# Moving the key and value projections of time mixing from plain fp32 matmuls to three-term hi/lo f32r products, with staged weights and borrowed activation buffers

A Trainium2 kernel in raw Bass, reviewed for correctness before it was run.

## The reference

~~~python
import numpy as np
import jax
import jax.numpy as jnp
def _softmax(x, axis=-1):
    return jax.nn.softmax(x, axis=axis)
def _gelu(x):
    return jax.nn.gelu(x, approximate=True)
def _silu(x):
    return jax.nn.silu(x)
def _sigmoid(x):
    return jax.nn.sigmoid(x)
def _layernorm(x, axis=-1, eps=1e-05):
    m = jnp.mean(x, axis=axis, keepdims=True)
    v = jnp.var(x, axis=axis, keepdims=True)
    return (x - m) / jnp.sqrt(v + eps)
def _scatter_add(tgt, idx, src, axis=0):
    return tgt.at[idx].add(src)
def _segment_sum(src, seg, n):
    return jax.ops.segment_sum(src, seg, n)
kernel_name = 'mk_macaron_d1_jaxref_r8_e4ce5d'
def setup_inputs(seed: int=0):
    np.random.seed(seed)
    _w = jnp.asarray
    def _L0_attn_setup():
        import jax, jax.numpy as jnp
        import numpy as np
        import math
        H = 256
        B = 4
        T = 256
        LAYERS = 24
        INDEX = 3
        EPS = 1e-05
        def _layer_norm(x, g, b):
            m = jnp.mean(x, axis=-1, keepdims=True)
            v = jnp.mean((x - m) ** 2, axis=-1, keepdims=True)
            return (x - m) * jax.lax.rsqrt(v + EPS) * g + b
        def _time_shift(x):
            return jnp.pad(x, ((0, 0), (1, 0), (0, 0)))[:, :-1, :]
        def _wkv_run(k, v, tm_first, tm_decay):
            C = k.shape[-1]
            aa = jnp.zeros((C,), k.dtype)
            bb = jnp.zeros((C,), k.dtype)
            pp = jnp.full((C,), -1e+38, k.dtype)
            ww = tm_first + k
            p = jnp.maximum(pp, ww)
            e1 = jnp.exp(pp - p)
            e2 = jnp.exp(ww - p)
            a = e1 * aa + e2 * v
            b = e1 * bb + e2
            return a / b
        key = jax.random.key(seed)
        ks = jax.random.split(key, 9)
        i = jnp.arange(H, dtype=jnp.float32)
        r01 = INDEX / (LAYERS - 1)
        r1pz = 1.0 - INDEX / LAYERS
        tm_decay = -5.0 + 8.0 * (i / (H - 1)) ** (0.7 + 1.3 * r01)
        zigzag = ((jnp.arange(H) + 1) % 3 - 1).astype(jnp.float32) * 0.5
        tm_first = jnp.float32(math.log(0.3)) + zigzag
        xr = i / H
        tm_mk = (xr ** r1pz)[None, None, :]
        tm_mv = tm_mk + 0.3 * r01
        tm_mr = (xr ** (0.5 * r1pz))[None, None, :]
        cm_mk = (xr ** r1pz)[None, None, :]
        cm_mr = (xr ** r1pz)[None, None, :]
        s = 1.0 / math.sqrt(H)
        s4 = 1.0 / math.sqrt(4 * H)
        Wk = jax.random.normal(ks[0], (H, H), jnp.float32) * s
        Wv = jax.random.normal(ks[1], (H, H), jnp.float32) * s
        Wr = jax.random.normal(ks[2], (H, H), jnp.float32) * s
        Wo = jax.random.normal(ks[3], (H, H), jnp.float32) * s
        Wkey = jax.random.normal(ks[4], (4 * H, H), jnp.float32) * s
        Wval = jax.random.normal(ks[5], (H, 4 * H), jnp.float32) * s4
        Wcr = jax.random.normal(ks[6], (H, H), jnp.float32) * s
        x = jax.random.normal(ks[7], (B, T, H), jnp.float32)
        return {'x': x, 'ln1_g': jnp.ones((H,), jnp.float32), 'ln1_b': jnp.zeros((H,), jnp.float32), 'ln2_g': jnp.ones((H,), jnp.float32), 'ln2_b': jnp.zeros((H,), jnp.float32), 'tm_decay': tm_decay, 'tm_first': tm_first, 'tm_mk': tm_mk, 'tm_mv': tm_mv, 'tm_mr': tm_mr, 'Wk': Wk, 'Wv': Wv, 'Wr': Wr, 'Wo': Wo, 'cm_mk': cm_mk, 'cm_mr': cm_mr, 'Wkey': Wkey, 'Wval': Wval, 'Wcr': Wcr}
    _L0_attn_in = _L0_attn_setup()
    def _L0_ffn_setup():
        import jax, jax.numpy as jnp
        import numpy as np
        B, S, H, I, E, NS, TOPK = (2, 128, 256, 176, 8, 1, 2)
        SCALE = 1.0
        key = jax.random.key(seed)
        ks = jax.random.split(key, 8)
        init = lambda k, shp: jax.random.normal(k, shp, dtype=jnp.float32) * 0.02
        return dict(x=jax.random.normal(ks[0], (B, S, H), dtype=jnp.float32), router_w=init(ks[1], (E, H)), shared_gate=init(ks[2], (I, H)), shared_up=init(ks[3], (I, H)), shared_down=init(ks[4], (H, I)), w_gate=init(ks[5], (E, I, H)), w_up=init(ks[6], (E, I, H)), w_down=init(ks[7], (E, H, I)))
    _L0_ffn_in = _L0_ffn_setup()
    _d = {'L0_attn_x': _L0_attn_in['x'], 'L0_attn_ln1_g': _L0_attn_in['ln1_g'], 'L0_attn_ln1_b': _L0_attn_in['ln1_b'], 'L0_attn_ln2_g': _L0_attn_in['ln2_g'], 'L0_attn_ln2_b': _L0_attn_in['ln2_b'], 'L0_attn_tm_decay': _L0_attn_in['tm_decay'], 'L0_attn_tm_first': _L0_attn_in['tm_first'], 'L0_attn_tm_mk': _L0_attn_in['tm_mk'], 'L0_attn_tm_mv': _L0_attn_in['tm_mv'], 'L0_attn_tm_mr': _L0_attn_in['tm_mr'], 'L0_attn_Wk': _L0_attn_in['Wk'], 'L0_attn_Wv': _L0_attn_in['Wv'], 'L0_attn_Wr': _L0_attn_in['Wr'], 'L0_attn_Wo': _L0_attn_in['Wo'], 'L0_attn_cm_mk': _L0_attn_in['cm_mk'], 'L0_attn_cm_mr': _L0_attn_in['cm_mr'], 'L0_attn_Wkey': _L0_attn_in['Wkey'], 'L0_attn_Wval': _L0_attn_in['Wval'], 'L0_attn_Wcr': _L0_attn_in['Wcr'], 'L0_ffn_router_w': _L0_ffn_in['router_w'], 'L0_ffn_shared_gate': _L0_ffn_in['shared_gate'], 'L0_ffn_shared_up': _L0_ffn_in['shared_up'], 'L0_ffn_shared_down': _L0_ffn_in['shared_down'], 'L0_ffn_w_gate': _L0_ffn_in['w_gate'], 'L0_ffn_w_up': _L0_ffn_in['w_up'], 'L0_ffn_w_down': _L0_ffn_in['w_down']}
    _x0 = _d['L0_attn_x']
    _d['L0_attn_x'] = jax.random.normal(jax.random.fold_in(jax.random.key(seed), 1), (2, 512, 256), dtype=_x0.dtype)
    del _x0
    return _d
def reference(L0_attn_x, L0_attn_ln1_g, L0_attn_ln1_b, L0_attn_ln2_g, L0_attn_ln2_b, L0_attn_tm_decay, L0_attn_tm_first, L0_attn_tm_mk, L0_attn_tm_mv, L0_attn_tm_mr, L0_attn_Wk, L0_attn_Wv, L0_attn_Wr, L0_attn_Wo, L0_attn_cm_mk, L0_attn_cm_mr, L0_attn_Wkey, L0_attn_Wval, L0_attn_Wcr, L0_ffn_router_w, L0_ffn_shared_gate, L0_ffn_shared_up, L0_ffn_shared_down, L0_ffn_w_gate, L0_ffn_w_up, L0_ffn_w_down):
    def _L0_attn_ref(x, ln1_g, ln1_b, ln2_g, ln2_b, tm_decay, tm_first, tm_mk, tm_mv, tm_mr, Wk, Wv, Wr, Wo, cm_mk, cm_mr, Wkey, Wval, Wcr):
        import jax, jax.numpy as jnp
        import numpy as np
        import math
        H = 256
        B = 4
        T = 256
        LAYERS = 24
        INDEX = 3
        EPS = 1e-05
        def _layer_norm(x, g, b):
            m = jnp.mean(x, axis=-1, keepdims=True)
            v = jnp.mean((x - m) ** 2, axis=-1, keepdims=True)
            return (x - m) * jax.lax.rsqrt(v + EPS) * g + b
        def _time_shift(x):
            return jnp.pad(x, ((0, 0), (1, 0), (0, 0)))[:, :-1, :]
        def _wkv_run(k, v, tm_first, tm_decay):
            C = k.shape[-1]
            aa = jnp.zeros((C,), k.dtype)
            bb = jnp.zeros((C,), k.dtype)
            pp = jnp.full((C,), -1e+38, k.dtype)
            ww = tm_first + k
            p = jnp.maximum(pp, ww)
            e1 = jnp.exp(pp - p)
            e2 = jnp.exp(ww - p)
            a = e1 * aa + e2 * v
            b = e1 * bb + e2
            return a / b
        h = _layer_norm(x, ln1_g, ln1_b)
        hh = _time_shift(h)
        k = (h * tm_mk + hh * (1 - tm_mk)) @ Wk.T
        v = (h * tm_mv + hh * (1 - tm_mv)) @ Wv.T
        r = (h * tm_mr + hh * (1 - tm_mr)) @ Wr.T
        wkv = _wkv_run(k, v, tm_first, tm_decay)
        x = x + jax.nn.sigmoid(r) * wkv @ Wo.T
        h = _layer_norm(x, ln2_g, ln2_b)
        hh = _time_shift(h)
        kk = (h * cm_mk + hh * (1 - cm_mk)) @ Wkey.T
        kv = jax.nn.silu(kk) @ Wval.T
        sr = jax.nn.sigmoid((h * cm_mr + hh * (1 - cm_mr)) @ Wcr.T)
        x = x + sr * kv
        return x
    def _L0_ffn_ref(x, router_w, shared_gate, shared_up, shared_down, w_gate, w_up, w_down):
        import jax, jax.numpy as jnp
        import numpy as np
        B, S, H, I, E, NS, TOPK = (2, 128, 256, 176, 8, 1, 2)
        SCALE = 1.0
        Bs, Ss, Hs = x.shape
        flat = x.reshape(-1, Hs)
        N = flat.shape[0]
        g = flat @ shared_gate.T
        u = flat @ shared_up.T
        shared_out = jax.nn.sigmoid(g) * u @ shared_down.T
        logits = flat @ router_w.T
        weights = jax.nn.softmax(logits, axis=-1)
        top_w, top_idx = jax.lax.top_k(weights, TOPK)
        top_w = top_w * SCALE
        comb = jnp.zeros_like(weights).at[jnp.arange(N)[:, None], top_idx].add(top_w)
        xb = flat.astype(jnp.bfloat16)
        wg = w_gate.astype(jnp.bfloat16)
        wu = w_up.astype(jnp.bfloat16)
        wd = w_down.astype(jnp.bfloat16)
        ge = jnp.einsum('nh,eih->nei', xb, wg)
        ue = jnp.einsum('nh,eih->nei', xb, wu)
        he = jax.nn.sigmoid(ge) * ue
        de = jnp.einsum('nei,ehi->neh', he, wd)
        routed = (comb.astype(jnp.bfloat16)[:, :, None] * de).astype(jnp.float32).sum(axis=1)
        return x + shared_out.reshape(Bs, Ss, Hs) + routed.reshape(Bs, Ss, Hs)
    x = L0_attn_x
    x = x + 0.5 * _L0_ffn_ref(_layernorm(x, axis=-1), L0_ffn_router_w, L0_ffn_shared_gate, L0_ffn_shared_up, L0_ffn_shared_down, L0_ffn_w_gate, L0_ffn_w_up, L0_ffn_w_down)
    x = x + _L0_attn_ref(_layernorm(x, axis=-1), L0_attn_ln1_g, L0_attn_ln1_b, L0_attn_ln2_g, L0_attn_ln2_b, L0_attn_tm_decay, L0_attn_tm_first, L0_attn_tm_mk, L0_attn_tm_mv, L0_attn_tm_mr, L0_attn_Wk, L0_attn_Wv, L0_attn_Wr, L0_attn_Wo, L0_attn_cm_mk, L0_attn_cm_mr, L0_attn_Wkey, L0_attn_Wval, L0_attn_Wcr)
    x = x + 0.5 * _L0_ffn_ref(_layernorm(x, axis=-1), L0_ffn_router_w, L0_ffn_shared_gate, L0_ffn_shared_up, L0_ffn_shared_down, L0_ffn_w_gate, L0_ffn_w_up, L0_ffn_w_down)
    return x
_drawn_inputs = setup_inputs
def setup_inputs(seed=0):
    import zlib
    import numpy as np
    out = dict(_drawn_inputs(seed))
    spreads = {'L0_attn_ln1_g': (1.0, 0.2),
     'L0_attn_ln1_b': (0.0, 0.354),
     'L0_attn_ln2_g': (1.0, 0.6),
     'L0_attn_ln2_b': (0.0, 0.614)}
    factors = {'L0_attn_cm_mr': 2.764,
     'L0_ffn_router_w': 8.0,
     'L0_ffn_shared_gate': 8.0,
     'L0_ffn_shared_up': 2.68,
     'L0_ffn_shared_down': 2.672,
     'L0_ffn_w_gate': 8.0,
     'L0_ffn_w_up': 8.0,
     'L0_ffn_w_down': 8.0}
    for name, (base, spread) in spreads.items():
        noise = np.random.default_rng([zlib.crc32(name.encode()), seed]).standard_normal(out[name].shape)
        drawn = base * np.exp(spread * noise) if base else spread * noise
        out[name] = jnp.asarray(drawn.astype(out[name].dtype))
    for name, factor in factors.items():
        out[name] = (out[name] * factor).astype(out[name].dtype)
    return out
~~~

## The kernel before

This version passed the check below.

Parts that the change does not touch are left out, as marked.

~~~python
from contextlib import ExitStack
import concourse.bass as bass
import numpy as np
from concourse import mybir
B, S, H = 2, 512, 256
E, I, TOPK = 8, 176, 2
FF = 4 * H
P = 128
T = S // P
KH = H // P
EC = E * I // P
SC = 3
TAIL = I - P
HALF = P // 2
ROUTER_AT = TAIL
QUAD = 32
QUAD_AT = ROUTER_AT // QUAD * QUAD
MC = FF // P
SLOTS = 4
ROWS = 6
LN_OF_PASS = [0, 1, 6, 7]
LN_OF_MIX = [2, 4]
LN_OF_CHAN = [3, 5]
BLOCK_OF_LN = [0, 1, 0, 0, 1, 1, 0, 1]
EPS = 1e-5
NO_HISTORY = -1e38
TINY = 1.1754944e-38
G1, B1, G2, B2, FIRST, MIX_R, MIX_K, MIX_V, CMIX_K, CMIX_R = range(10)
NVEC = 10
# ... lines 30 to 50 left out
RING = ring_steps()
STEP = {step: n for n, step in enumerate(RING)}
ACT_READS = {"shared": 1, "expert": 1, "r": 2, "k": 0, "v": 0, "key": 2}
DVE_READS = {"shared": 1, "expert": 1, "r": 0, "k": 2, "v": 2, "key": 2}
# ... lines 55 to 58 left out
def macaron_kernel(nc, x_d, expert_gu_d, expert_down_d, shared_gu_d, shared_down_d,
                   rkv_d, wo_d, cr_d, key_d, val_d, vec_d, ident_d, tie_d, out_d):
    f32, f32r, bf16 = mybir.dt.float32, mybir.dt.float32r, mybir.dt.bfloat16
    ALU, ACT, AX = mybir.AluOpType, mybir.ActivationFunctionType, mybir.AxisListType
    ctx = ExitStack()
    with ctx:
        def sb(name, shape, dt=f32):
            return ctx.enter_context(nc.sbuf_tensor(name, shape, dt))
        def sem(name):
            return ctx.enter_context(nc.semaphore(name))
        expert_gu = sb("expert_gu", [P, EC, 2, KH, P], bf16)
        expert_down = sb("expert_down", [P, EC, H], bf16)
        shared_gu_hi = sb("shared_gu_hi", [P, SC, KH, P], f32r)
        shared_gu_lo = sb("shared_gu_lo", [P, SC, KH, P], f32r)
        shared_down_hi = sb("shared_down_hi", [P, 2, H], f32r)
        shared_down_lo = sb("shared_down_lo", [P, 2, H], f32r)
        rkv_w = sb("rkv_w", [P, 3, KH, H])
        wo_w = sb("wo_w", [P, KH, H])
        cr_w = sb("cr_w", [P, KH, H])
        key_hi = sb("key_hi", [P, KH, FF], f32r)
        key_lo = sb("key_lo", [P, KH, FF], f32r)
        val_hi = sb("val_hi", [P, MC, H], f32r)
        val_lo = sb("val_lo", [P, MC, H], f32r)
        vec = sb("vec", [P, NVEC, KH])
        first_rel = sb("first_rel", [P, KH])
        ident = sb("ident", [P, P])
        ident_bf = sb("ident_bf", [P, P], bf16)
        tie = sb("tie", [P, E, E])
        minus_half = sb("minus_half", [P, T])
        X = sb("X", [P, B, T, H])
# ... lines 89 to 121 left out
        silu_lo = sb("silu_lo", [P, SLOTS, S], f32r)
        key_stage = mixed[:, 0:2, :, :].rearrange("p a k s -> p (a k s)")
        val_stage = mixed[:, 1:3, :, :].rearrange("p a k s -> p (a k s)")
        shared_gu = sig_r[:].rearrange("p k s -> p (k s)")[:, 0:SC * KH * P]
        cr_in = e2_inv
        logitsT = delta[:, 0, :]
        sig_f = cr_in
        shared_down = e2[:, 0, 0:2 * H]
        shared_tail = [silu_hi[:, 2 * b, :] for b in range(B)]
        shared_main_hi = [silu_hi[:, 2 * b + 1, :] for b in range(B)]
        shared_main_lo = [silu_lo[:, 2 * b + 1, :] for b in range(B)]
        key_in = e2
        sig_cr = inner[:, 3:7, :].rearrange("p c s -> p (c s)").bitcast(f32).rearrange("p (t h) -> p t h", h=H)
        sig_key = inner[:, EC - 4:EC, :].rearrange("p c s -> p (c s)").bitcast(f32).rearrange("p (n s) -> p n s", s=S)
        rwkv = ww_rel
        bank = [ctx.enter_context(nc.psum_tensor(f"bank{n}", [P, S], f32)) for n in range(8)]
        OUT, TR = 4, 6
        def comb_all(j, c):
            return comb_rows[:, (j * EC + c) % ROWS, :]
        def ring_bank(n, side):
            return bank[2 * side + n % 2]
        def tok(n, t):
            return bank[n + t // 2][:, (t % 2) * H:(t % 2 + 1) * H]
        def pair_of(buf, q):
            return buf[:, 2 * q:2 * q + 2, :].rearrange("p t h -> p (t h)")
        x0_loaded = [sem(f"x0_loaded{h}") for h in range(2)]
        x1_loaded = sem("x1_loaded")
        ident_loaded = sem("ident_loaded")
        consts_loaded = sem("consts_loaded")
        shared_loaded = sem("shared_loaded")
        shared_down_loaded = sem("shared_down_loaded")
        GROUPS = [(0, 2), (2, 5), (5, 8), (8, 11)]
        gu_loaded = [sem(f"gu_loaded{n}") for n in range(len(GROUPS))]
        down_loaded = sem("down_loaded")
        rkv_loaded = sem("rkv_loaded")
        wo_loaded = sem("wo_loaded")
        cr_loaded = sem("cr_loaded")
        key_loaded = sem("key_loaded")
        val_loaded = sem("val_loaded")
        stored = sem("stored")
        consts_ready = sem("consts_ready")
        shared_lo_ready = sem("shared_lo_ready")
        bn_done = sem("bn_done")
        aggr_done = sem("aggr_done")
        var_ready = sem("var_ready")
        normed_ready = sem("normed_ready")
        actT_lo_ready = sem("actT_lo_ready")
        offset_ready = sem("offset_ready")
        max_ready = sem("max_ready")
        shift_ready = sem("shift_ready")
        soft_step = sem("soft_step")
        comb_ready = sem("comb_ready")
        dve_read_ring = sem("dve_read_ring")
        own_residual_ready = sem("own_residual_ready")
        inner_ready = sem("inner_ready")
        shared_inner_lo_ready = sem("shared_inner_lo_ready")
        ffn_done = sem("ffn_done")
        delta_ready = sem("delta_ready")
        mixed_ready = sem("mixed_ready")
        key_in_ready = sem("key_in_ready")
        cr_in_ready = sem("cr_in_ready")
        key_in_lo_ready = sem("key_in_lo_ready")
        rwkv_ready = sem("rwkv_ready")
        silu_lo_ready = sem("silu_lo_ready")
        x2_ready = sem("x2_ready")
        y_ready = sem("y_ready")
        n2_ready = sem("n2_ready")
        shared_hi_ready = sem("shared_hi_ready")
        actT_bf_ready = sem("actT_bf_ready")
        actT_copied = sem("actT_copied")
        hT_copied = sem("hT_copied")
        exp_ready = sem("exp_ready")
        combT_ready = sem("combT_ready")
        act_read_ring = sem("act_read_ring")
        e2_ready = sem("e2_ready")
        key_in_hi_ready = sem("key_in_hi_ready")
        sig_cr_ready = sem("sig_cr_ready")
        shared_down_hi_ready = sem("shared_down_hi_ready")
        shared_inner_hi_ready = sem("shared_inner_hi_ready")
        key_w_hi_ready = sem("key_w_hi_ready")
        val_hi_ready = sem("val_hi_ready")
        silu_hi_ready = sem("silu_hi_ready")
        half_ready = sem("half_ready")
        rstd_ready = sem("rstd_ready")
        inner_rstd_ready = sem("inner_rstd_ready")
        halved = sem("halved")
        half_residual_ready = sem("half_residual_ready")
        bcast_first = sem("bcast_first")
        bcast_ready = sem("bcast_ready")
        key_w_lo_ready = sem("key_w_lo_ready")
        gain_ready = sem("gain_ready")
        shared_down_lo_ready = sem("shared_down_lo_ready")
        val_lo_ready = sem("val_lo_ready")
        x12_ready = sem("x12_ready")
        chan_done = sem("chan_done")
        transposed = sem("transposed")
        logits_made = sem("logits_made")
        combT_made = sem("combT_made")
        ring_filled = sem("ring_filled")
        down_made = sem("down_made")
        wo_made = sem("wo_made")
        cr_made = sem("cr_made")
        val_step = sem("val_step")
        val_made = sem("val_made")
        block = ctx.enter_context(nc.Block())
        def x_half(b, h):
            return x_d[b].rearrange("(t p) h -> p t h", p=P)[:, 2 * h:2 * h + 2, :]
        @block.sync
        def _(sp):
            for h in range(2):
                sp.dma_start(X[:, 0, 2 * h:2 * h + 2, :], x_half(0, h)).then_inc(x0_loaded[h], 16)
            sp.dma_start(ident[:, :], ident_d).then_inc(ident_loaded, 16)
            sp.dma_start(shared_gu, shared_gu_d).then_inc(shared_loaded, 16)
            sp.dma_start(shared_down, shared_down_d).then_inc(shared_down_loaded, 16)
            sp.dma_start(X[:, 1, :, :], x_d[1].rearrange("(t p) h -> p t h", p=P)).then_inc(x1_loaded, 16)
            sp.dma_start(vec[:, :, :], vec_d).then_inc(consts_loaded, 16)
            sp.dma_start(tie[:, :, :], tie_d).then_inc(consts_loaded, 16)
            sp.wait_ge(gu_loaded[1], 16)
            sp.dma_start(key_stage, key_d).then_inc(key_loaded, 16)
            sp.wait_ge(down_loaded, 16)
            sp.wait_ge(key_w_lo_ready, 4)
            sp.dma_start(val_stage, val_d).then_inc(val_loaded, 16)
            sp.dma_start(rkv_w[:, :, :, :], rkv_d).then_inc(rkv_loaded, 16)
            sp.dma_start(wo_w[:, :, :], wo_d).then_inc(wo_loaded, 16)
            sp.dma_start(cr_w[:, :, :], cr_d).then_inc(cr_loaded, 16)
            for b in range(B):
                for q in range(2):
                    sp.wait_ge(ffn_done, 2 * (2 + b) + q + 1)
                    sp.dma_start(out_d[b].rearrange("(t p) h -> p t h", p=P)[:, 2 * q:2 * q + 2, :],
                                 X1[:, b, 2 * q:2 * q + 2, :]).then_inc(stored, 16)
            sp.wait_ge(stored, 16 * 2 * B)
        @block.gpsimd
        def _(pool):
            g = nc.gpsimd
            def inv_std(q, halves=range(2)):
                for h in halves:
                    tiles = slice(2 * h, 2 * h + 2)
                    pool.wait_ge(var_ready, 2 * q + h + 1)
                    g.tensor_tensor(rstd[:, q, 0, tiles], var_eps[:, q, 0, tiles], minus_half[:, tiles],
                                    ALU.pow).then_inc(rstd_ready, 1)
# ... lines 262 to 264 left out
            def half_residual(j):
                b = j % 2
                for h in range(2):
                    pool.wait_ge(normed_ready, T * LN_OF_PASS[j] + 2 * h + 2)
                    g.tensor_tensor(pair_of(X1[:, b], h), pair_of(normed[:, b], h),
                                    minus_half[:, 0:1].broadcast_to([P, 2 * H]), ALU.mult).then_inc(halved, 1)
                    pool.wait_ge(halved, 2 * (j - 1) + h + 1)
                    g.tensor_tensor(pair_of(X[:, b], h), pair_of(X[:, b], h), pair_of(X1[:, b], h),
                                    ALU.subtract).then_inc(half_residual_ready, 1)
            firsts = [0]
            def broadcast_comb(j, lo, hi, norms):
                pool.wait_ge(combT_ready, j + 1)
                pool.wait_ge(rstd_ready, 2 * norms)
                if j == 1:
                    pool.wait_ge(key_w_lo_ready, 4)
                if (j, lo) == (1, 8):
                    pool.wait_ge(gain_ready, KH)
                if j == 2:
                    pool.wait_ge(x12_ready, B)
                for c in range(lo, hi):
                    if j * EC + c >= ROWS:
                        pool.wait_ge(inner_ready, j * EC + c - ROWS + 1)
                    low, rows, high = expert_rows(c)
                    def row(e):
                        return combT[32 * (e % 4):32 * (e % 4) + 1, e // 4, :]
                    if high is not None:
                        g.partition_broadcast(comb_all(j, c), row(high)).then_inc(bcast_first, 1)
                        firsts[0] += 1
                        pool.wait_ge(bcast_first, firsts[0])
                        g.partition_broadcast(comb_all(j, c)[0:rows, :], row(low),
                                              channels=rows).then_inc(bcast_ready, 1)
                    else:
                        g.partition_broadcast(comb_all(j, c), row(low)).then_inc(bcast_ready, 1)
                    pool.wait_ge(bcast_ready, j * EC + c + 1)
            def split_key_weights():
                kh, kl = (w[:, :, :].rearrange("p k m -> p (k m)") for w in (key_hi, key_lo))
                for n in range(4):
                    cols = slice(n * S, (n + 1) * S)
                    pool.wait_ge(key_w_hi_ready, n + 1)
                    g.tensor_tensor(kl[:, cols], key_stage[:, cols], kh[:, cols].bitcast(f32),
                                    ALU.subtract).then_inc(key_w_lo_ready, 1)
            def split_value_weights():
                pool.wait_ge(val_hi_ready, 1)
                vh, vl = (w[:, :, :].rearrange("p m h -> p (m h)") for w in (val_hi, val_lo))
                for n in range(4):
                    cols = slice(n * S, (n + 1) * S)
                    g.tensor_tensor(vl[:, cols], val_stage[:, cols], vh[:, cols].bitcast(f32),
                                    ALU.subtract).then_inc(val_lo_ready, 1)
            def split_shared(j, s):
                if s == 0 and j == 1:
                    pool.wait_ge(inner_rstd_ready, 1)
                if s == 0 and j == 2:
                    pool.wait_ge(rstd_ready, 2 * LN_OF_PASS[3] + 1)
                pool.wait_ge(shared_inner_hi_ready, 2 * j + s + 1)
                rows = slice(HALF, P) if s == 0 else slice(0, P)
                hi = (shared_main_hi if s else shared_tail)[j % 2][rows, :]
                lo = (shared_main_lo if s else shared_tail)[j % 2][rows, :]
                g.tensor_tensor(lo, sig_f[rows, s, :], hi.bitcast(f32), ALU.subtract).then_inc(shared_inner_lo_ready, 1)
                if s == 0:
                    pool.wait_ge(shared_inner_lo_ready, 2 * j + 1)
            def r_over_b(b):
                for k in range(KH):
                    pool.wait_ge(e2_ready, 4 * b + 2 * k + 2)
                    g.tensor_tensor(e2_inv[:, k, :], e2_inv[:, k, :], sig_r[:, k, :], ALU.mult).then_inc(gain_ready, 1)
            def add_x1(b):
                pool.wait_ge(normed_ready, T * (LN_OF_CHAN[b] + 1))
                g.tensor_tensor(X2[:, b], X1[:, b], X2[:, b], ALU.add).then_inc(x12_ready, 1)
            def add_channel_mix(b):
                for q in range(2):
                    pool.wait_ge(y_ready, 2 * b + q + 1)
                    pool.wait_ge(x12_ready, b + 1)
                    g.tensor_tensor(pair_of(X[:, b], q), pair_of(sig_cr, q), pair_of(X2[:, b], q),
                                    ALU.add).then_inc(chan_done, 1)
            g.memset(minus_half[:, :], -0.5).then_inc(half_ready, 1)
            for n, (lo, hi) in enumerate(GROUPS):
                g.dma_start(expert_gu[:, lo:hi].rearrange("p c g k m -> p (c g k m)"),
                            expert_gu_d[:, lo:hi].rearrange("p c g k m -> p (c g k m)")).then_inc(gu_loaded[n], 16)
                if n == 2:
                    pool.wait_ge(half_ready, 1)
                    inv_std(0)
            g.dma_start(expert_down[:, :, :], expert_down_d).then_inc(down_loaded, 16)
            inv_std(1)
            pool.wait_ge(shared_down_hi_ready, 1)
            g.tensor_tensor(shared_down_lo[:].rearrange("p s h -> p (s h)"), shared_down,
                            shared_down_hi[:].rearrange("p s h -> p (s h)").bitcast(f32),
                            ALU.subtract).then_inc(shared_down_lo_ready, 1)
            split_key_weights()
            broadcast_comb(0, 0, EC, norms=2)
            split_value_weights()
            inv_std(2)
            for s in range(2):
                split_shared(1, s)
            broadcast_comb(1, 0, 8, norms=3)
            r_over_b(0)
            broadcast_comb(1, 8, EC, norms=3)
            half_residual(1)
            inv_std(3)
            inv_std(4)
            add_x1(0)
            r_over_b(1)
            inv_std(5)
            add_channel_mix(0)
            inv_std(6)
            add_x1(1)
            add_channel_mix(1)
# ... lines 370 to 377 left out
        def _(act):
            a = nc.scalar.activation
            def filled(n, side):
                act.wait_ge(ring_filled, 2 * n + side + 1)
            def copy_actT(j):
                for k in range(KH):
                    act.wait_ge(transposed, KH * LN_OF_PASS[j] + k + 1)
                    a(actT_bf[:, j % 2, k, :], bank[TR + k][:, :], ACT.Copy).then_inc(actT_bf_ready, 1)
                for k in range(KH):
                    a(actT_hi[:, j % 2, k, :], bank[TR + k][:, :], ACT.Copy).then_inc(actT_copied, 1)
            def copy_hi(j, k):
                act.wait_ge(transposed, KH * LN_OF_PASS[j] + k + 1)
                a(actT_hi[:, j % 2, k, :], bank[TR + k][:, :], ACT.Copy).then_inc(actT_copied, 1)
            def copy_bf(j, k):
                act.wait_ge(actT_lo_ready, KH * j + k + 1)
                a(actT_bf[:, j % 2, k, :], bank[TR + k][:, :], ACT.Copy).then_inc(actT_bf_ready, 1)
            def copy_hT(i, gain, offset, chunks=range(KH)):
                for k in chunks:
                    act.wait_ge(transposed, KH * (i + 2) + k + 1)
                    if i in (1, 3):
                        act.wait_ge(mixed_ready, 3 * (i + 1))
                    if i == 2:
                        act.wait_ge(cr_in_ready, KH)
                    a(hT[:, k, 1:S + 1], bank[TR + k][:, :], ACT.Identity, bias=vec[:, offset, k:k + 1],
                      scale=vec[:, gain, k:k + 1]).then_inc(hT_copied, 1)
            def keep_inner_norm(q):
                b = BLOCK_OF_LN[q]
                act.wait_ge(offset_ready, b + 1)
                for t in range(T):
                    a(X2[:, b, t, :], X1[:, b, t, :], ACT.Identity, bias=offset[:, b, t:t + 1],
                      scale=rstd[:, q, 1, t:t + 1]).then_inc(n2_ready, 1)
            def exp_logits(j):
                act.wait_ge(shift_ready, j + 1)
                a(sig_neg[:, j % 2], shifted[:, j % 2], ACT.Sigmoid, scale=-1.0)
                a(weight[:, j % 2], shifted[:, j % 2], ACT.Sigmoid).then_inc(exp_ready, 1)
            def copy_combT(j):
                act.wait_ge(combT_made, j + 1)
                if j:
                    act.wait_ge(bcast_ready, j * EC)
                a(combT[:].rearrange("p h s -> p (h s)"), bank[TR + 1][:, :].bitcast(bf16),
                  ACT.Copy).then_inc(combT_ready, 1)
            def sigmoid_used(n):
                if n >= 2:
                    act.wait_ge(dve_read_ring, dve_reads(n - 2))
            def expert(j, c):
                n = STEP["expert", j, c]
                filled(n, 0)
                sigmoid_used(n)
                a(sig_bf[:, n % 2, :], ring_bank(n, 0)[:, :], ACT.Sigmoid).then_inc(act_read_ring, 1)
            def shared(j, s):
                n = STEP["shared", j, s]
                filled(n, 0)
                if j:
                    act.wait_ge(shared_inner_lo_ready, 2 * j - 1 + s)
                if s == 0:
                    a(logitsT[QUAD_AT:QUAD_AT + QUAD, :], ring_bank(n, 1)[QUAD_AT:QUAD_AT + QUAD, :],
                      ACT.Copy).then_inc(act_read_ring, 1)
                    a(sig_f[HALF:P, s, :], ring_bank(n, 1)[0:HALF, :], ACT.Sigmoid).then_inc(act_read_ring, 1)
                else:
                    a(sig_f[:, s, :], ring_bank(n, 0)[:, :], ACT.Sigmoid).then_inc(act_read_ring, 1)
            def round_shared(j, s):
                n = STEP["shared", j, s]
                act.wait_ge(dve_read_ring, dve_reads(n))
                if s == 0:
                    a(shared_tail[j % 2][HALF:P, :], sig_f[HALF:P, s, :], ACT.Copy)
                    a(shared_tail[j % 2][0:HALF, :], sig_f[HALF:P, s, :], ACT.Copy).then_inc(shared_inner_hi_ready, 1)
                else:
                    a(shared_main_hi[j % 2], sig_f[:, s, :], ACT.Copy).then_inc(shared_inner_hi_ready, 1)
            def r_sigmoid(b):
                n = STEP["r", b, 0]
                if b:
                    act.wait_ge(gain_ready, KH * b)
                for k in range(KH):
                    filled(n, k)
                    a(sig_r[:, k, :], ring_bank(n, k)[:, :], ACT.Sigmoid).then_inc(act_read_ring, 1)
            def k_exp(b):
                n = STEP["k", b, 0]
                if b == 0:
                    act.wait_ge(shared_inner_lo_ready, 4)
                for k in range(KH):
                    act.wait_ge(dve_read_ring, dve_reads(n) - KH + k + 1)
                    a(e2[:, k, :], ww_rel[:, k, :], ACT.Exp).then_inc(e2_ready, 1)
                    a(e2_inv[:, k, :], ww_rel[:, k, :], ACT.Exp, scale=-1.0).then_inc(e2_ready, 1)
            def cr_sigmoid(b):
                for q in range(2):
                    act.wait_ge(cr_made, 2 * b + q + 1)
                    if b:
                        act.wait_ge(chan_done, 2 * b)
                    a(pair_of(sig_cr, q), bank[TR + q][:, :], ACT.Sigmoid).then_inc(sig_cr_ready, 1)
            def round_key_in(b):
                for k in range(KH):
                    act.wait_ge(key_in_ready, KH * b + k + 1)
                    a(actT_hi[:, b, k, :], key_in[:, k, :], ACT.Copy).then_inc(key_in_hi_ready, 1)
            def key(b, i):
                n = STEP["key", b, i]
                if (b, i) > (0, 0):
                    act.wait_ge(silu_lo_ready, b * MC + 2 * i)
                for side in range(2):
                    m = 2 * i + side
                    filled(n, side)
                    a(sig_key[:, m % 2, :], ring_bank(n, side)[:, :], ACT.Sigmoid).then_inc(act_read_ring, 1)
                for side in range(2):
                    m = 2 * i + side
                    act.wait_ge(dve_read_ring, dve_reads(n) - 1 + side)
                    a(silu_hi[:, m % SLOTS, :], sig_key[:, side, :], ACT.Copy).then_inc(silu_hi_ready, 1)
            def round_key_weights(n):
                act.wait_ge(key_loaded, 16)
                cols = slice(n * S, (n + 1) * S)
                a(key_hi[:].rearrange("p k m -> p (k m)")[:, cols], key_stage[:, cols], ACT.Copy).then_inc(key_w_hi_ready, 1)
            act.wait_ge(consts_ready, 2)
            a(sig_neg[:, 0, 0, 0:1], hT[:, 0, 0:1], ACT.Sigmoid)
            act.wait_ge(shared_loaded, 16)
            a(shared_gu_hi[:].rearrange("p s k m -> p (s k m)"), shared_gu, ACT.Copy).then_inc(shared_hi_ready, 1)
            def experts(j, lo, hi):
                for c in range(lo, hi):
                    expert(j, c)
            copy_actT(0)
            experts(0, 0, 2)
            act.wait_ge(shared_down_loaded, 16)
            a(shared_down_hi[:].rearrange("p s h -> p (s h)"), shared_down, ACT.Copy).then_inc(shared_down_hi_ready, 1)
            shared(0, 0)
            experts(0, 2, 4)
# ... lines 500 to 513 left out
            round_shared(0, 1)
            copy_bf(1, 0)
            expert(0, 9)
            copy_bf(1, 1)
            shared(1, 0)
            expert(0, 10)
            round_shared(1, 0)
            exp_logits(1)
            shared(1, 1)
            round_shared(1, 1)
            act.wait_ge(val_loaded, 16)
            a(val_hi[:].rearrange("p m h -> p (m h)"), val_stage, ACT.Copy).then_inc(val_hi_ready, 1)
            copy_combT(1)
            experts(1, 0, 3)
            copy_hT(0, G1, B1, [0])
            expert(1, 3)
            copy_hT(0, G1, B1, [1])
            experts(1, 4, 7)
            keep_inner_norm(2)
            r_sigmoid(0)
            expert(1, 7)
            k_exp(0)
            experts(1, 8, EC)
            copy_hT(1, G2, B2)
            round_key_in(0)
            cr_sigmoid(0)
            key(0, 0)
            key(0, 1)
            copy_hT(2, G1, B1)
            keep_inner_norm(4)
            r_sigmoid(1)
            k_exp(1)
            key(0, 2)
            key(0, 3)
            copy_hT(3, G2, B2)
            round_key_in(1)
            key(1, 0)
            cr_sigmoid(1)
            key(1, 1)
            key(1, 2)
            copy_actT(2)
            key(1, 3)
# ... lines 556 to 581 left out
        def _(dve):
# ... lines 583 to 585 left out
            PARTS = 9
# ... lines 587 to 675 left out
            def split_shared(j, s):
# ... lines 677 to 679 left out
                lo = (shared_main_lo if s else shared_tail)[j % 2][rows, :]
                v.tensor_tensor(lo, sig_f[rows, s, :], hi.bitcast(f32), ALU.subtract).then_inc(shared_inner_lo_ready, 1)
            def times_comb(j, lo, hi=None):
                for c in range(lo, lo + 1 if hi is None else hi):
# ... lines 684 to 705 left out
            def take_delta(chunks=range(KH)):
                for k in chunks:
                    deltas[0] += 1
                    dve.wait_ge(hT_copied, deltas[0])
                    v.tensor_tensor(delta[:, k, :], hT[:, k, 1:S + 1], hT[:, k, 0:S], ALU.subtract).then_inc(delta_ready, 1)
            def mix_into(dst, m, k):
                return v.scalar_tensor_tensor(dst, delta[:, k, :], vec[:, m, k:k + 1], hT[:, k, 0:S], ALU.mult, ALU.add)
            def mix(b, w):
                if b == 0 and w == 0:
                    dve.wait_ge(key_w_lo_ready, 4)
                if b:
                    dve.wait_ge(ring_filled, 2 * STEP["rkv"[w], b - 1, 0] + 2)
                for k in range(KH):
                    dve.wait_ge(delta_ready, KH * 2 * b + k + 1)
                    mix_into(mixed[:, w, k, :], (MIX_R, MIX_K, MIX_V)[w], k).then_inc(mixed_ready, 1)
            def key_part(b):
                n = STEP["k", b, 0]
                if b:
                    dve.wait_ge(wo_made, 2 * b)
                for k in range(KH):
                    filled(n, k)
                    v.tensor_scalar(ww_rel[:, k, :], ring_bank(n, k)[:, :], first_rel[:, k:k + 1], 0.0,
                                    ALU.add, ALU.min).then_inc(dve_read_ring, 1)
            def wkv_part(b):
                n = STEP["v", b, 0]
                for k in range(KH):
                    filled(n, k)
                    dve.wait_ge(e2_ready, 4 * b + 2 * k + 1)
                    v.tensor_tensor(e2[:, k, :], e2[:, k, :], ring_bank(n, k)[:, :], ALU.mult).then_inc(dve_read_ring, 1)
                for k in range(KH):
                    dve.wait_ge(dve_read_ring, dve_reads(n) - KH + k + 1)
# ... lines 737 to 756 left out
            def split_key_in(b):
                for k in range(KH):
                    dve.wait_ge(key_in_hi_ready, KH * b + k + 1)
                    v.tensor_tensor(actT_lo[:, b, k, :], key_in[:, k, :], actT_hi[:, b, k, :].bitcast(f32),
                                    ALU.subtract).then_inc(key_in_lo_ready, 1)
            def key_silu(b, i, split=True):
                n = STEP["key", b, i]
                for side in range(2):
# ... lines 765 to 769 left out
                    elif b0 >= 0:
                        dve.wait_ge(val_step, (MC // 2 - 1) * b0 + i0 + 1)
                    v.tensor_tensor(sig_key[:, side, :], sig_key[:, side, :], ring_bank(n, side)[:, :],
                                    ALU.mult).then_inc(dve_read_ring, 1)
# ... lines 774 to 847 left out
            expert(1, 1)
            norm_half(2, X1, 1)
            expert(1, 2)
            inner_offset(2)
            take_delta([0])
            expert(1, 3)
            take_delta([1])
            expert(1, 4)
            mix(0, 0)
            experts(1, 5, 7)
            mix(0, 1)
            times_comb(1, 0, 3)
            expert(1, 7)
            mix(0, 2)
            key_part(0)
            times_comb(1, 3, 7)
            wkv_part(0)
            experts(1, 8, 10)
            times_comb(1, 7, 9)
            add_time_mix(0, 0)
            add_time_mix(0, 1)
            expert(1, 10)
            times_comb(1, 9, EC)
            norm(3, X2)
            finish_ffn(1, 0)
            take_delta()
            mix_cr(0)
            mix_key(0)
            split_key_in(0)
            finish_ffn(1, 1)
            key_silu(0, 0)
            norm(4, X1)
            inner_offset(4)
            key_silu(0, 1)
            take_delta()
            mix(1, 0)
            mix(1, 1)
            mix(1, 2)
            key_part(1)
            wkv_part(1)
            key_silu(0, 2)
            add_time_mix(1, 0)
            add_time_mix(1, 1)
            key_silu(0, 3, split=False)
            norm(5, X2)
            split_silu(0, 3)
            take_delta()
            mix_cr(1)
            mix_key(1)
            split_key_in(1)
            gate_value(0, 0)
# ... lines 899 to 950 left out
        def _(pe):
# ... lines 952 to 1008 left out
            def expert(j, c):
# ... lines 1010 to 1013 left out
                for side in range(2):
                    ring_free(n, side)
                    for k in range(KH):
                        last = mm(ring_bank(n, side)[:, :], expert_gu[:, c, side, k, :], actT_bf[:, j % 2, k, :],
                                  start=(k == 0), stop=(k == KH - 1))
                    last.then_inc(ring_filled, 1)
            def shared(j, s):
                n = STEP["shared", j, s]
                pe.wait_ge(actT_lo_ready, KH * (j + 1))
                for side in range(2) if s else [1]:
                    ring_free(n, side)
                    chunk = 1 + side if s else 0
                    split_product(ring_bank(n, side)[:, :],
                                  lambda k: shared_gu_hi[:, chunk, k, :], lambda k: shared_gu_lo[:, chunk, k, :],
                                  lambda k: actT_hi[:, j % 2, k, :], lambda k: actT_lo[:, j % 2, k, :],
                                  ).then_inc(ring_filled, 1 if s else 2)
            def down(j, q):
                for t in (2 * q, 2 * q + 1):
                    down_tile(j, t)
            def down_tile(j, t):
# ... lines 1034 to 1046 left out
                         (shared_tail[b], shared_down_hi[:, 0, :]),
                         (shared_tail[b][0:HALF, :], shared_down_lo[0:HALF, 0, :])]
                for n, (x, w) in enumerate(terms):
                    mm(tok(OUT, t), x[:, cols], w, start=(n == 0), stop=False)
                for c in range(EC):
                    if t == 0:
                        pe.wait_ge(inner_ready, j * EC + c + 1)
                    last = mm(tok(OUT, t), inner[:, c, cols], expert_down[:, c, :], start=False, stop=(c == EC - 1))
                if t % 2:
                    last.then_inc(down_made, 1)
            def rkv(w, b):
                n = STEP["rkv"[w], b, 0]
                if b == 0 and w == 0:
                    pe.wait_ge(rkv_loaded, 16)
                pe.wait_ge(mixed_ready, 6 * b + KH * w + KH)
                for m in range(KH):
                    ring_free(n, m)
                    for k in range(KH):
                        last = mm(ring_bank(n, m)[:, :], rkv_w[:, w, k, m * P:(m + 1) * P], mixed[:, w, k, :],
                                  start=(k == 0), stop=(k == KH - 1))
                    last.then_inc(ring_filled, 1)
            def project_out(b):
                if b == 0:
                    pe.wait_ge(wo_loaded, 16)
                pe.wait_ge(rwkv_ready, KH * (b + 1))
                pe.wait_ge(hT_copied, KH * (2 * b + 1))
                for t in range(T):
                    for k in range(KH):
                        last = mm(tok(TR, t), rwkv[:, k, t * P:(t + 1) * P], wo_w[:, k, :],
                                  start=(k == 0), stop=(k == KH - 1))
                    if t % 2:
                        last.then_inc(wo_made, 1)
            def chan_r(b):
                if b == 0:
# ... lines 1081 to 1083 left out
                for t in range(T):
# ... lines 1085 to 1087 left out
                    if t % 2:
                        last.then_inc(cr_made, 1)
            def key(b, i):
                n = STEP["key", b, i]
# ... lines 1092 to 1094 left out
                for side in range(2):
                    ring_free(n, side)
                    ms = slice((2 * i + side) * P, (2 * i + side + 1) * P)
                    split_product(ring_bank(n, side)[:, :], lambda k: key_hi[:, k, ms], lambda k: key_lo[:, k, ms],
                                  lambda k: actT_hi[:, b, k, :], lambda k: actT_lo[:, b, k, :]).then_inc(ring_filled, 1)
            def value(b, i):
                if i == 0:
# ... lines 1102 to 1106 left out
                for q in range(2):
# ... lines 1108 to 1115 left out
                    if i == MC // 2 - 1:
                        last.then_inc(val_made, 1)
                    elif q == 1:
                        last.then_inc(val_step, 1)
# ... lines 1120 to 1208 left out
def kernel(**inputs):
# ... lines 1210 to 1245 left out
    args = [nc.dram_tensor(n, v.shape, mybir.dt.from_np(v.dtype), kind="ExternalInput").ap() for n, v in arrays.items()]
    args.append(nc.dram_tensor("result", (B, S, H), mybir.dt.float32, kind="ExternalOutput").ap())
# ... lines 1248 to 1251 left out
~~~

## The change

The k and v products of the time-mixing step now use the same rounded-plus-remainder split as the shared expert and the channel-mix key. Their weights are staged in `ww_rel`, rounded by ScalarE into `kv_hi`, and GpSimd writes the remainder to `kv_lo`. The mixed inputs are split per block into `actT_hi`/`actT_lo` for k, and into slots 0 and 1 of `silu_hi`/`silu_lo` for v. The r product stays in fp32 with its own `r_w`.

~~~diff
--- before.py
+++ after.py
@@ -71,9 +71,11 @@
         shared_gu_hi = sb("shared_gu_hi", [P, SC, KH, P], f32r)
         shared_gu_lo = sb("shared_gu_lo", [P, SC, KH, P], f32r)
         shared_down_hi = sb("shared_down_hi", [P, 2, H], f32r)
         shared_down_lo = sb("shared_down_lo", [P, 2, H], f32r)
-        rkv_w = sb("rkv_w", [P, 3, KH, H])
+        r_w = sb("r_w", [P, KH, H])
+        kv_hi = sb("kv_hi", [P, 2, KH, H], f32r)
+        kv_lo = sb("kv_lo", [P, 2, KH, H], f32r)
         wo_w = sb("wo_w", [P, KH, H])
         cr_w = sb("cr_w", [P, KH, H])
         key_hi = sb("key_hi", [P, KH, FF], f32r)
         key_lo = sb("key_lo", [P, KH, FF], f32r)
@@ -130,8 +132,11 @@
         shared_tail = [silu_hi[:, 2 * b, :] for b in range(B)]
         shared_main_hi = [silu_hi[:, 2 * b + 1, :] for b in range(B)]
         shared_main_lo = [silu_lo[:, 2 * b + 1, :] for b in range(B)]
         key_in = e2
+        kv_stage = ww_rel[:].rearrange("p k s -> p (k s)")
+        kv_in_hi = [[actT_hi[:, b], silu_hi[:, 0:KH]] for b in range(B)]
+        kv_in_lo = [[actT_lo[:, b], silu_lo[:, 0:KH]] for b in range(B)]
         sig_cr = inner[:, 3:7, :].rearrange("p c s -> p (c s)").bitcast(f32).rearrange("p (t h) -> p t h", h=H)
         sig_key = inner[:, EC - 4:EC, :].rearrange("p c s -> p (c s)").bitcast(f32).rearrange("p (n s) -> p n s", s=S)
         rwkv = ww_rel
         bank = [ctx.enter_context(nc.psum_tensor(f"bank{n}", [P, S], f32)) for n in range(8)]
@@ -152,9 +157,10 @@
         shared_down_loaded = sem("shared_down_loaded")
         GROUPS = [(0, 2), (2, 5), (5, 8), (8, 11)]
         gu_loaded = [sem(f"gu_loaded{n}") for n in range(len(GROUPS))]
         down_loaded = sem("down_loaded")
-        rkv_loaded = sem("rkv_loaded")
+        kv_loaded = sem("kv_loaded")
+        r_loaded = sem("r_loaded")
         wo_loaded = sem("wo_loaded")
         cr_loaded = sem("cr_loaded")
         key_loaded = sem("key_loaded")
         val_loaded = sem("val_loaded")
@@ -177,8 +183,9 @@
         shared_inner_lo_ready = sem("shared_inner_lo_ready")
         ffn_done = sem("ffn_done")
         delta_ready = sem("delta_ready")
         mixed_ready = sem("mixed_ready")
+        kv_in_lo_ready = sem("kv_in_lo_ready")
         key_in_ready = sem("key_in_ready")
         cr_in_ready = sem("cr_in_ready")
         key_in_lo_ready = sem("key_in_lo_ready")
         rwkv_ready = sem("rwkv_ready")
@@ -193,8 +200,10 @@
         exp_ready = sem("exp_ready")
         combT_ready = sem("combT_ready")
         act_read_ring = sem("act_read_ring")
         e2_ready = sem("e2_ready")
+        kv_w_hi_ready = sem("kv_w_hi_ready")
+        kv_in_hi_ready = sem("kv_in_hi_ready")
         key_in_hi_ready = sem("key_in_hi_ready")
         sig_cr_ready = sem("sig_cr_ready")
         shared_down_hi_ready = sem("shared_down_hi_ready")
         shared_inner_hi_ready = sem("shared_inner_hi_ready")
@@ -211,8 +220,9 @@
         key_w_lo_ready = sem("key_w_lo_ready")
         gain_ready = sem("gain_ready")
         shared_down_lo_ready = sem("shared_down_lo_ready")
         val_lo_ready = sem("val_lo_ready")
+        kv_w_lo_ready = sem("kv_w_lo_ready")
         x12_ready = sem("x12_ready")
         chan_done = sem("chan_done")
         transposed = sem("transposed")
         logits_made = sem("logits_made")
@@ -240,9 +250,10 @@
             sp.dma_start(key_stage, key_d).then_inc(key_loaded, 16)
             sp.wait_ge(down_loaded, 16)
             sp.wait_ge(key_w_lo_ready, 4)
             sp.dma_start(val_stage, val_d).then_inc(val_loaded, 16)
-            sp.dma_start(rkv_w[:, :, :, :], rkv_d).then_inc(rkv_loaded, 16)
+            sp.dma_start(kv_stage, rkv_d[:, 1:3].rearrange("p w k m -> p (w k m)")).then_inc(kv_loaded, 16)
+            sp.dma_start(r_w[:, :, :], rkv_d[:, 0]).then_inc(r_loaded, 16)
             sp.dma_start(wo_w[:, :, :], wo_d).then_inc(wo_loaded, 16)
             sp.dma_start(cr_w[:, :, :], cr_d).then_inc(cr_loaded, 16)
             for b in range(B):
                 for q in range(2):
@@ -309,8 +320,14 @@
                 for n in range(4):
                     cols = slice(n * S, (n + 1) * S)
                     g.tensor_tensor(vl[:, cols], val_stage[:, cols], vh[:, cols].bitcast(f32),
                                     ALU.subtract).then_inc(val_lo_ready, 1)
+            def split_kv_weights():
+                for w in range(2):
+                    pool.wait_ge(kv_w_hi_ready, w + 1)
+                    g.tensor_tensor(kv_lo[:, w].rearrange("p k m -> p (k m)"), kv_stage[:, w * KH * H:(w + 1) * KH * H],
+                                    kv_hi[:, w].rearrange("p k m -> p (k m)").bitcast(f32),
+                                    ALU.subtract).then_inc(kv_w_lo_ready, 1)
             def split_shared(j, s):
                 if s == 0 and j == 1:
                     pool.wait_ge(inner_rstd_ready, 1)
                 if s == 0 and j == 2:
@@ -353,8 +370,9 @@
             split_value_weights()
             inv_std(2)
             for s in range(2):
                 split_shared(1, s)
+            split_kv_weights()
             broadcast_comb(1, 0, 8, norms=3)
             r_over_b(0)
             broadcast_comb(1, 8, EC, norms=3)
             half_residual(1)
@@ -463,8 +481,14 @@
                     act.wait_ge(cr_made, 2 * b + q + 1)
                     if b:
                         act.wait_ge(chan_done, 2 * b)
                     a(pair_of(sig_cr, q), bank[TR + q][:, :], ACT.Sigmoid).then_inc(sig_cr_ready, 1)
+            def round_kv_in(b, w):
+                if b:
+                    act.wait_ge(val_step, 1)
+                for k in range(KH):
+                    act.wait_ge(mixed_ready, 6 * b + KH * (w + 1) + k + 1)
+                    a(kv_in_hi[b][w][:, k, :], mixed[:, w + 1, k, :], ACT.Copy).then_inc(kv_in_hi_ready, 1)
             def round_key_in(b):
                 for k in range(KH):
                     act.wait_ge(key_in_ready, KH * b + k + 1)
                     a(actT_hi[:, b, k, :], key_in[:, k, :], ACT.Copy).then_inc(key_in_hi_ready, 1)
@@ -522,25 +546,33 @@
             shared(1, 1)
             round_shared(1, 1)
             act.wait_ge(val_loaded, 16)
             a(val_hi[:].rearrange("p m h -> p (m h)"), val_stage, ACT.Copy).then_inc(val_hi_ready, 1)
+            act.wait_ge(kv_loaded, 16)
+            for w in range(2):
+                a(kv_hi[:, w].rearrange("p k m -> p (k m)"), kv_stage[:, w * KH * H:(w + 1) * KH * H],
+                  ACT.Copy).then_inc(kv_w_hi_ready, 1)
             copy_combT(1)
             experts(1, 0, 3)
             copy_hT(0, G1, B1, [0])
             expert(1, 3)
             copy_hT(0, G1, B1, [1])
             experts(1, 4, 7)
+            round_kv_in(0, 0)
             keep_inner_norm(2)
             r_sigmoid(0)
             expert(1, 7)
+            round_kv_in(0, 1)
             k_exp(0)
             experts(1, 8, EC)
             copy_hT(1, G2, B2)
             round_key_in(0)
             cr_sigmoid(0)
             key(0, 0)
             key(0, 1)
             copy_hT(2, G1, B1)
+            round_kv_in(1, 0)
+            round_kv_in(1, 1)
             keep_inner_norm(4)
             r_sigmoid(1)
             k_exp(1)
             key(0, 2)
@@ -717,8 +749,13 @@
                     dve.wait_ge(ring_filled, 2 * STEP["rkv"[w], b - 1, 0] + 2)
                 for k in range(KH):
                     dve.wait_ge(delta_ready, KH * 2 * b + k + 1)
                     mix_into(mixed[:, w, k, :], (MIX_R, MIX_K, MIX_V)[w], k).then_inc(mixed_ready, 1)
+            def split_kv_in(b, w):
+                for k in range(KH):
+                    dve.wait_ge(kv_in_hi_ready, (2 * b + w) * KH + k + 1)
+                    v.tensor_tensor(kv_in_lo[b][w][:, k, :], mixed[:, w + 1, k, :],
+                                    kv_in_hi[b][w][:, k, :].bitcast(f32), ALU.subtract).then_inc(kv_in_lo_ready, 1)
             def key_part(b):
                 n = STEP["k", b, 0]
                 if b:
                     dve.wait_ge(wo_made, 2 * b)
@@ -856,10 +893,12 @@
             mix(0, 0)
             experts(1, 5, 7)
             mix(0, 1)
             times_comb(1, 0, 3)
+            split_kv_in(0, 0)
             expert(1, 7)
             mix(0, 2)
+            split_kv_in(0, 1)
             key_part(0)
             times_comb(1, 3, 7)
             wkv_part(0)
             experts(1, 8, 10)
@@ -882,8 +921,10 @@
             take_delta()
             mix(1, 0)
             mix(1, 1)
             mix(1, 2)
+            split_kv_in(1, 0)
+            split_kv_in(1, 1)
             key_part(1)
             wkv_part(1)
             key_silu(0, 2)
             add_time_mix(1, 0)
@@ -1055,16 +1096,26 @@
                 if t % 2:
                     last.then_inc(down_made, 1)
             def rkv(w, b):
                 n = STEP["rkv"[w], b, 0]
-                if b == 0 and w == 0:
-                    pe.wait_ge(rkv_loaded, 16)
-                pe.wait_ge(mixed_ready, 6 * b + KH * w + KH)
+                if w == 0:
+                    if b == 0:
+                        pe.wait_ge(r_loaded, 16)
+                    pe.wait_ge(mixed_ready, 6 * b + KH)
+                else:
+                    pe.wait_ge(kv_w_lo_ready, w)
+                    pe.wait_ge(kv_in_lo_ready, (2 * b + w) * KH)
                 for m in range(KH):
                     ring_free(n, m)
-                    for k in range(KH):
-                        last = mm(ring_bank(n, m)[:, :], rkv_w[:, w, k, m * P:(m + 1) * P], mixed[:, w, k, :],
-                                  start=(k == 0), stop=(k == KH - 1))
+                    ms = slice(m * P, (m + 1) * P)
+                    if w == 0:
+                        for k in range(KH):
+                            last = mm(ring_bank(n, m)[:, :], r_w[:, k, ms], mixed[:, 0, k, :],
+                                      start=(k == 0), stop=(k == KH - 1))
+                    else:
+                        last = split_product(ring_bank(n, m)[:, :],
+                                             lambda k: kv_hi[:, w - 1, k, ms], lambda k: kv_lo[:, w - 1, k, ms],
+                                             lambda k: kv_in_hi[b][w - 1][:, k, :], lambda k: kv_in_lo[b][w - 1][:, k, :])
                     last.then_inc(ring_filled, 1)
             def project_out(b):
                 if b == 0:
                     pe.wait_ge(wo_loaded, 16)
~~~

## The check

The check is the build for the chip, then a run in the instruction-level simulator with its race detector on. The run must end, and the outputs must be finite and agree with the reference within bounds. The ways it can end:

A. it passes
B. a data race: two accesses to the same memory (SBUF, PSUM or DRAM) that nothing orders, a PSUM bank conflict among them
C. a semaphore race: a wait that different increments can meet, or an increment or clear that is not ordered with a wait and can change what the wait sees
D. deadlock or hang: instructions wait on each other for ever, whether the build finds the cycle, the simulator stops, or the run times out
E. NaN or inf turns up in an output or on the way
F. wrong values: finite, but they differ from the reference by more than the check allows
G. a read of memory that was never written or still holds another tile's data, or an access out of bounds
H. the build refuses the kernel: no space, an operand or instruction that the hardware rules do not allow, or a check of the builder such as low-precision accumulation
I. the chip stops the program with an error

## The review, before the run

**Reuse of `ww_rel` as `kv_stage` (riskiest).** The DMA fills 2·2·256 = 1024 floats per partition, exactly `[KH, S]`. ScalarE reads after `kv_loaded`; GpSimd reads after `kv_w_hi_ready` 1 and 2. The next writer is `key_part(0)` on VectorE.
- Chunk 0 overwrites the k half. It is ordered: the k matmul waits `kv_w_lo_ready` >= 1, and `key_part` waits for `ring_filled`.
- Chunk 1 overwrites the v half, which the second `split_kv_weights` instruction reads. No wait on `kv_w_lo_ready` >= 2 lies on that path, because only the v step has it.
- The order comes from `times_comb(1, 0, 3)`, earlier on VectorE. It consumes broadcasts that GpSimd issues after `split_kv_weights()`, so it must wait on `bcast_ready` above 11.
- The Trainium skill's GPSIMD Engine Reference says each core works through its instructions in turn, and an instruction completes only when all eight cores signal. A finished broadcast therefore implies a finished split.
- The earlier version apparently relied on the same property: `mix(0, 1)` overwrites `val_stage` with no visible wait on `val_lo_ready`, apparently covered by `rstd_ready`. A detector that does not order a broadcast after earlier GpSimd work would report a race here.

**`silu_hi`/`silu_lo` slots 0 and 1, block 0.** The last earlier readers are the `down(0, ...)` matmuls on `shared_tail[0]` and `shared_main_*[0]`. `mixed` for block 0 descends from X1 over all tokens, hence from every `down(0)` tile, so `mixed_ready` carries the order. Pass 1 uses slots 2 and 3. `key(0, 0)` rewrites slots 0 and 1 only after its ring step, which follows v.

**The same slots, block 1.** `key(0, 0)` left slots 0 and 1 for `value(0, 0)`. `round_kv_in(1, ...)` waits `val_step` >= 1, which is that value step. VectorE inherits it through `kv_in_hi_ready`. `key(0, 2)` rewrites the slots only after ring steps later than v.

**`actT_hi`/`actT_lo`.** Block b uses half b, whose shared-expert readers have finished. `round_key_in(b)` depends on the time-mix output, hence on the k matmul. `key(0, ...)` reads half 0 while block 1 writes half 1.

**`mixed`.** `mix(1, w)` waits for the old ring step. The new readers precede it, since that matmul waits for the lo split.

**Counts.** `mixed_ready` waits are 3,4 and 5,6, then 9,10 and 11,12, within 6 per block. `kv_in_hi_ready` runs 1 to 8. The `kv_in_lo_ready` waits are 2, 4, 6, 8, matching `(2 * b + w) * KH`. `kv_w_lo_ready` waits 1 and 2 of 2.

**Progress.** `round_kv_in(0, 0)` follows sigmoids 5 and 6, which VectorE needs before `mix(0, 1)`. `round_kv_in(0, 1)` follows sigmoid 7, needed before `mix(0, 2)`. GpSimd's new wait depends on ScalarE copies whose own wait is for a DMA, `kv_loaded`, and which come right after the `val_hi` copy that GpSimd has already waited for. For block 1, `val_step` requires TensorE to run `value(0, 0)` before k of block 1. That listing is omitted; filling the gap while block 1 is normalised is the natural order, but the reverse would deadlock.

**Layouts and dtypes.** `rkv_d[:, 1:3]` is k then v, matching `kv_hi[:, w - 1]` and `mixed[:, w + 1]`. Rounding, subtraction with `bitcast(f32)` and `split_product` follow the key path with the same 128 by 512 shapes. `split_product` returns an instruction, so `last.then_inc` works.

**Space.** `r_w`, `kv_hi` and `kv_lo` take 10 KiB against 6 KiB before. A tally of visible buffers, with hidden ones guessed, is about 200 KiB, under the roughly 208 KiB that the skill's SBUF page gives as usable.

**Numerics.** Only the lo·lo term is dropped, as already accepted elsewhere in the kernel. The router sees differences near fp32 rounding.

Least trust: `key_part(0)` chunk 1 over the v half of `kv_stage`, then the hidden place of `value(0, 0)`.

A 66%, B 16%, C 2%, D 8%, E 1%, F 3%, G 1%, H 3%, I 0%.

Forecast: A

## The result

The version passed the check.

## Why

The run ended, raised no race and agreed with the reference. The points below give the order behind that, as far as the printed lines show it.

**`ww_rel` as `kv_stage`.** The tightest place is `key_part(0)` writing chunk 1 while the v half of the staged weights might still be read.
- ScalarE's read of that half comes before `round_kv_in(0, 0)` in its own order, and VectorE waits for `kv_in_hi_ready` before it reaches `key_part(0)`.
- GpSimd's read has no direct wait on this path, because the k matmul asks only `kv_w_lo_ready` >= 1. The cover is the place of `split_kv_weights()` ahead of `broadcast_comb(1, 0, 8, norms=3)`. `times_comb(1, 0, 3)` uses those broadcasts, and VectorE runs it before `key_part(0)`. The wait inside `times_comb` stands in lines left out.

Two small moves would break this (not run).
- With the split between `broadcast_comb(1, 0, 8, norms=3)` and `r_over_b(0)`, nothing visible would order the second split before `key_part(0)` chunk 1. On the printed lines that would be a race.
- With the split after `r_over_b(0)`, GpSimd would wait in `r_over_b(0)` for `e2_ready`, ahead of the split in its own order. `e2_ready` needs `key_part(0)`, which needs the k matmul, which waits for `kv_w_lo_ready`. That would be a deadlock.

**Slots 0 and 1 of `silu_hi` and `silu_lo`, block 1.** `key(0, 0)` leaves values there for `value(0, 0)`. ScalarE waits `act.wait_ge(val_step, 1)` before overwriting them, and VectorE inherits that through `kv_in_hi_ready`. Without that wait nothing printed would keep the v input from replacing values not yet multiplied (not run).

The next writer is `key(0, 2)`. VectorE runs `wkv_part(1)`, which waits for both v fills, before `key_silu(0, 2)`. ScalarE's rounding into `silu_hi` waits for `dve_read_ring` from that step, so the v matmuls have finished reading.

**Progress at that wait.** TensorE's k step for block 1 waits for `kv_in_lo_ready` >= 6, which needs ScalarE past `val_step` >= 1. Since the run ended and TensorE works in order, `value(0, 0)` must stand before `rkv(1, 1)`. The reverse order would hang.

**Counts.** VectorE adds `KH` = 2 to `kv_in_lo_ready` per call, over four calls: (0,0), (0,1), (1,0), (1,1). The waits `(2 * b + w) * KH` are 2, 4, 6 and 8. ScalarE's `mixed_ready` waits are 3, 4, 5, 6 and then 9, 10, 11, 12. A `kv_in_lo_ready` wait one too low could let a matmul read an unfinished remainder (not run).

**`mixed`.** The old `mixed_ready` wait on TensorE is gone for k and v. That is sound because a finished remainder implies a finished rounding, which implies a finished mix.

**Numbers.** `rkv_d[:, 1:3]` stages k then v, and the code indexes `w - 1` into `kv_hi` and `w + 1` into `mixed`, consistently. The values agreed within bounds.

**Not settled.** The evidence gives no error margin and no speed. It does not show which chain the race detector used for the v half, nor how much SBUF is left.

## On a chip

The order of `key_part(0)` after the v-half split rests on a later broadcast's completion, with no wait on `kv_w_lo_ready` >= 2 before it. The skill's GPSIMD Engine Reference supports this, since each core finishes its share before the next instruction and completion needs all eight cores, but no chip run is shown. Nothing shown says how closely f32r products on the chip match those of the simulator.

## The review in hindsight

The forecast was right. The step that decided it was tracing `key_part(0)` chunk 1 back through "`times_comb(1, 0, 3)`, earlier on VectorE" to the place of `split_kv_weights()` in GpSimd's order, after seeing that no wait on `kv_w_lo_ready` >= 2 covers it. Reading the missing wait alone would have suggested a race.

The review also singled out the position of `value(0, 0)` as the hidden condition for progress. The completed run settles it.

Two steps were thinner. "`key(0, 2)` rewrites the slots only after ring steps later than v" was stated without its chain, though the printed VectorE order, `wkv_part(1)` before `key_silu(0, 2)`, together with ScalarE's wait on `dve_read_ring`, gives it. The figure of about 200 KiB rested on guessed sizes for buffers not printed, so it was weak support for dismissing a refused build; the firm number was the growth from 6 to 10 KiB per partition.

## What to carry to other kernels

When a change stages data in a buffer that is borrowed from a later step, list every reader of each part and find what orders the next writer after each of them. The order may come from another engine's program order, joined to a wait on the completion of a later instruction there, rather than from the semaphore that bears the buffer's name, so moving that call can create a race or a deadlock. When a new wait is added on one engine, check that the instruction that meets it stands before anything that depends on the waiter.
